# A change to a kernel

A Trainium2 kernel in Tile for eight cores. Each change is traced through the code before it is run; then its result is given, and at the end why.

## The inputs

From the reference program:

~~~python
kernel_name = 'mk_sandwich_d1_jaxref_r4_4d6cee'
~~~

The reference program's inputs, by name, type and shape, before any split over the cores:

~~~text
L0_attn_x: bfloat16 [8, 512, 256]
L0_attn_norm_w: bfloat16 [256]
L0_attn_norm_b: bfloat16 [256]
L0_attn_in_w: bfloat16 [1024, 256]
L0_attn_in_b: bfloat16 [1024]
L0_attn_conv_w: bfloat16 [512, 1, 4]
L0_attn_conv_b: bfloat16 [512]
L0_attn_xproj_w: bfloat16 [33, 512]
L0_attn_A_log: bfloat16 [16]
L0_attn_D: bfloat16 [512]
L0_attn_out_w: bfloat16 [256, 512]
L0_attn_out_b: bfloat16 [256]
L0_ffn_n1_w: bfloat16 [256]
L0_ffn_n2_w: bfloat16 [256]
L0_ffn_wq: bfloat16 [256, 256]
L0_ffn_wk: bfloat16 [256, 256]
L0_ffn_wv: bfloat16 [256, 256]
L0_ffn_wo: bfloat16 [256, 256]
L0_ffn_qn_w: bfloat16 [16]
L0_ffn_kn_w: bfloat16 [16]
L0_ffn_gate_w: bfloat16 [4, 256]
L0_ffn_e0_up: bfloat16 [512, 256]
L0_ffn_e0_down: bfloat16 [256, 512]
L0_ffn_e1_w1: bfloat16 [512, 256]
L0_ffn_e1_w2: bfloat16 [512, 256]
L0_ffn_e1_down: bfloat16 [256, 512]
L0_ffn_e2_l1: bfloat16 [512, 256]
L0_ffn_e2_l2: bfloat16 [512, 512]
L0_ffn_e2_l3: bfloat16 [512, 512]
L0_ffn_e2_l4: bfloat16 [256, 512]
L0_ffn_e3_down: bfloat16 [256, 256]
L0_ffn_e3_up: bfloat16 [512, 256]
L0_ffn_e3_out: bfloat16 [256, 512]
~~~

## The kernel

This version passes the check below.

~~~python
import concourse.bass as bass
import concourse.tile as tile
from concourse import mybir
from concourse.replica_groups import get_cc_xor_peer_info
ACT = mybir.ActivationFunctionType
ALU = mybir.AluOpType
F32 = mybir.dt.float32
F16 = mybir.dt.float16
BF16 = mybir.dt.bfloat16
AX = mybir.AxisListType
LN_EPS = 1e-5
RMS_EPS = 1.1920929e-07
FMAX = 3.0e38
def input_shard_spec():
    return {"L0_attn_x": (("core_a", "core_b", "hbm"), None, None)}
def kernel(tc, ins, outs):
    nc = tc.nc
    out = outs[0]
    v, s, g, pe, sp = nc.vector, nc.scalar, nc.gpsimd, nc.tensor, nc.sync
    I = {k.replace("L0_attn_", "a_").replace("L0_ffn_", "f_"): t[:] for k, t in ins.items()}
    from contextlib import ExitStack
    with ExitStack() as es:
        cst = es.enter_context(tc.sbuf_pool(name="cst", bufs=1))
        wk = es.enter_context(tc.sbuf_pool(name="wk", bufs=2))
        big = es.enter_context(tc.psum_pool(name="big", bufs=2))
        sm = es.enter_context(tc.psum_pool(name="sm", bufs=4))
        es.enter_context(tc.manual_schedule(engines={mybir.EngineType.Activation}))
        def C(shape, dt, name):
            return cst.tile(shape, dt, name=name)
        def W(shape, dt, name, bufs=2):
            return wk.tile(shape, dt, name=name, tag=name, bufs=bufs)
        def bigt(shape=(128, 4, 256)):
            return big.tile(list(shape), F32, name="bigp", tag="bigp")
        def smt(shape, dt=F32):
            return sm.tile(list(shape), dt, name="smp", tag="smp")
        def wload(key, name, O, nI, lo=0):
            t = C([128, nI, O], BF16, name)
            sp.dma_start_transpose(out=t[:], in_=I[key][lo:lo + O, :])
            return t
        s.preload_act_table(ACT.Silu)
        x_sb = C([128, 4, 256], BF16, "x_sb")
        xv = I["a_x"][0].rearrange("(t p) c -> p t c", p=128)
        sp.dma_start(out=x_sb[:, 0:2, :], in_=xv[:, 0:2, :])
        sp.dma_start(out=x_sb[:, 2:4, :], in_=xv[:, 2:4, :])
        in_wT = wload("a_in_w", "in_wT", 1024, 2)
        v1 = C([12, 128], BF16, "v1")
        v2 = C([12, 128], BF16, "v2")
        cw = C([4, 512], BF16, "cw")
        s.dma_start(out=v1[0:2, :], in_=I["a_norm_w"].rearrange("(n p) -> n p", p=128))
        s.dma_start(out=v1[2:4, :], in_=I["a_norm_b"].rearrange("(n p) -> n p", p=128))
        s.dma_start(out=v1[4:12, :], in_=I["a_in_b"].rearrange("(n p) -> n p", p=128))
        s.dma_start(out=cw[:], in_=I["a_conv_w"].rearrange("(n p) o k -> n (p o k)", p=128))
        s.dma_start(out=v2[0:4, :], in_=I["a_conv_b"].rearrange("(n p) -> n p", p=128))
        s.dma_start(out=v2[4:8, :], in_=I["a_D"].rearrange("(n p) -> n p", p=128))
        s.dma_start(out=v2[8:10, :], in_=I["f_n1_w"].rearrange("(n p) -> n p", p=128))
        s.dma_start(out=v2[10:12, :], in_=I["f_n2_w"].rearrange("(n p) -> n p", p=128))
        xp = C([16, 512], BF16, "xp")
        s.dma_start(out=xp[:], in_=I["a_xproj_w"][17:33, :])
        out_wT = wload("a_out_w", "out_wT", 256, 4)
        outb = C([1, 256], BF16, "outb")
        sp.dma_start(out=outb[:], in_=I["a_out_b"].unsqueeze(0))
        wqkv = C([128, 2, 768], BF16, "wqkv")
        for j, key in enumerate(("f_wq", "f_wk", "f_wv")):
            sp.dma_start_transpose(out=wqkv[:, :, 256 * j:256 * j + 256], in_=I[key])
        wrow = C([1, 2, 128], BF16, "wrow")
        sp.dma_start(out=wrow[:, 0, :].rearrange("o (a b) -> o a b", b=16), in_=I["f_qn_w"].unsqueeze(0).unsqueeze(0).broadcast_to([1, 8, 16]))
        sp.dma_start(out=wrow[:, 1, :].rearrange("o (a b) -> o a b", b=16), in_=I["f_kn_w"].unsqueeze(0).unsqueeze(0).broadcast_to([1, 8, 16]))
        woT = wload("f_wo", "woT", 192, 2, 64)
        gate = C([4, 256], BF16, "gate")
        sp.dma_start(out=gate[:], in_=I["f_gate_w"])
        w1T = wload("f_e1_w1", "w1T", 512, 2)
        w2T = wload("f_e1_w2", "w2T", 512, 2)
        l1T = wload("f_e2_l1", "l1T", 512, 2)
        e0uT = wload("f_e0_up", "e0uT", 512, 2)
        l2T = wload("f_e2_l2", "l2T", 512, 4)
        e3dnT = wload("f_e3_down", "e3dnT", 256, 2)
        l3T = wload("f_e2_l3", "l3T", 512, 4)
        e1dT = wload("f_e1_down", "e1dT", 192, 4, 64)
        e0dT = wload("f_e0_down", "e0dT", 192, 4, 64)
        e3uT = wload("f_e3_up", "e3uT", 512, 2)
        l4T = wload("f_e2_l4", "l4T", 192, 4, 64)
        e3oT = wload("f_e3_out", "e3oT", 192, 4, 64)
        zer = C([128, 512], BF16, "zer")
        g.memset(zer[:], 0.0)
        oneb = C([128, 128], BF16, "oneb")
        idb = C([128, 128], BF16, "idb")
        idh = C([128, 128], F16, "idh")
        g.memset(oneb[:], 1.0)
        for i_ in (idh, idb):
            g.affine_select(out=i_[:], in_=oneb[:], pattern=[[-1, 128]], compare_op=ALU.is_equal,
                            fill=0.0, base=0, channel_multiplier=1)
        def warm(n):
            ps = smt([128, 512])
            for _ in range(n):
                pe.matmul(ps[:], lhsT=zer[:, 0:128], rhs=zer[:], start=True, stop=True)
        warm(14)
        mh = C([128, 8], F32, "mh")
        g.memset(mh[:], -0.5)
        ee = C([128, 8], F32, "ee")
        g.memset(ee[:], 2.718281828459045)
        epsc = C([128, 1], F32, "epsc")
        g.memset(epsc[:], RMS_EPS)
        onesr = C([1, 128], BF16, "onesr")
        g.memset(onesr[:], 2.0)
        sixt = C([16, 128], BF16, "sixt")
        g.memset(sixt[:], 1.0 / 16)
        xiT = C([128, 4, 515], F16, "xiT")
        g.memset(xiT[:, :, 0:3], 0.0)
        vf = C([128, 24], F32, "vf")
        p = smt([128, 12], BF16)
        pe.transpose(out=p[:], in_=v1[:], identity=idb[0:12, 0:12])
        v.tensor_copy(out=vf[:, 0:12], in_=p[:])
        vg = C([128, 16], F32, "vg")
        p = smt([128, 28], BF16)
        cwv = cw[:].rearrange("n (p k) -> n p k", k=4)
        for k in range(4):
            pe.transpose(out=p[:, 12 + 4 * k:16 + 4 * k], in_=cwv[:, :, k], identity=idb[0:4, 0:4])
        pe.transpose(out=p[:, 0:12], in_=v2[:], identity=idb[0:12, 0:12])
        p_late = p
        OFF = {"norm_w": 0, "norm_b": 2, "in_b": 4, "conv_b": 12, "D": 16, "n1": 20, "n2": 22}
        def col(key, i):
            return vf[:, OFF[key] + i:OFF[key] + i + 1]
        dp1 = C([128, 4], F32, "dp1")
        dg = C([128, 4, 4, 128], F16, "dg")
        wc = C([128, 4, 128], F16, "wc")
        mw = C([128, 16], F32, "mw")
        gT = C([128, 2, 4], F16, "gT")
        va = C([128, 4, 16, 17], BF16, "va")
        def consts1():
            v.tensor_copy(out=vg[:], in_=p_late[:, 12:28])
            v.tensor_copy(out=vf[:, 12:24], in_=p_late[:, 0:12])
            for k in range(4):
                for n in range(4):
                    v.tensor_scalar(out=dg[:, k, n, :], in0=idh[:], scalar1=vg[:, 4 * k + n:4 * k + n + 1],
                                    scalar2=None, op0=ALU.mult)
            v.tensor_scalar(out=dp1[:], in0=vf[:, 16:20], scalar1=2.0, scalar2=1.0, op0=ALU.mult, op1=ALU.add)
        def consts2():
            ps = smt([128, 4, 128])
            for k in range(4):
                pe.matmul(ps[:, k, :], lhsT=xp[:, k * 128:(k + 1) * 128], rhs=sixt[:], start=True, stop=True)
            v.tensor_copy(out=wc[:], in_=ps[:])
        def consts3():
            wp = C([1, 128], F32, "wp")
            v.tensor_tensor(out=wp[:], in0=wrow[:, 0, :], in1=wrow[:, 1, :], op=ALU.mult)
            on1 = C([1, 16], F32, "on1")
            g.memset(on1[:], 1.0)
            ps = smt([128, 16])
            pe.matmul(ps[:], lhsT=wp[:], rhs=on1[:], start=True, stop=True)
            m1 = C([128, 2, 8], F32, "m1")
            m2 = C([128, 2, 8], F32, "m2")
            m3 = C([128, 2, 8], F32, "m3")
            g.memset(m1[:], 1.0)
            g.affine_select(out=m2[:], in_=m1[:], pattern=[[0, 2], [-16, 8]], compare_op=ALU.is_ge, fill=0.0,
                            base=0, channel_multiplier=1)
            g.affine_select(out=m3[:], in_=m2[:], pattern=[[0, 2], [16, 8]], compare_op=ALU.is_ge, fill=0.0,
                            base=15, channel_multiplier=-1)
            v.tensor_tensor(out=mw[:], in0=m3[:].rearrange("p a b -> p (a b)"), in1=ps[:], op=ALU.mult)
            g.memset(va[:, :, :, 16:17], 1.0)
        def consts4():
            pg = smt([128, 2, 4], BF16)
            for k in range(2):
                pe.transpose(out=pg[:, k, :], in_=gate[:, k * 128:(k + 1) * 128], identity=idb[0:4, 0:4])
            v.tensor_copy(out=gT[:], in_=pg[:])
        def pw(out_, in_, n):
            g.tensor_tensor(out=out_, in0=in_, in1=mh[:, 0:n], op=ALU.pow)
        rs1 = C([128, 4], F32, "rs1")
        vv = C([128, 4, 256], F16, "vv")
        xnT = C([128, 2, 512], F16, "xnT")
        def lnx(h):
            T = slice(2 * h, 2 * h + 2)
            N = slice(256 * h, 256 * h + 256)
            st = W([128, 2, 6], F32, "st")
            mv = W([128, 2, 2], F32, "mv")
            for t in range(2):
                v.bn_stats(out=st[:, t, :], in_=x_sb[:, 2 * h + t, :])
                v.bn_aggr(out=mv[:, t, :], in_=st[:, t, :])
            rr = W([128, 2, 2], F32, "rr")
            rv = W([128, 2], F32, "rv")
            v.tensor_scalar(out=rr[:, 1, :], in0=mv[:, :, 1], scalar1=1.0 + LN_EPS, scalar2=LN_EPS * LN_EPS,
                            op0=ALU.mult, op1=ALU.add)
            pw(rv[:], rr[:, 1, :], 2)
            v.tensor_scalar(out=rr[:, 0, :], in0=mv[:, :, 1], scalar1=LN_EPS, scalar2=0.25, op0=ALU.add, op1=ALU.mult)
            pw(rs1[:, T], rr[:, 0, :], 2)
            p = smt([128, 2, 2, 128], F16)
            for t in range(2):
                v.tensor_scalar(out=vv[:, 2 * h + t, :], in0=x_sb[:, 2 * h + t, :], scalar1=mv[:, t, 0:1],
                                scalar2=rv[:, t:t + 1], op0=ALU.subtract, op1=ALU.mult)
                for k in range(2):
                    pe.transpose(out=p[:, k, t, :], in_=vv[:, 2 * h + t, k * 128:(k + 1) * 128], identity=idh[:])
            for k in range(2):
                v.tensor_scalar(out=xnT[:, k, N], in0=p[:, k].rearrange("p a b -> p (a b)"),
                                scalar1=col("norm_w", k), scalar2=col("norm_b", k), op0=ALU.mult, op1=ALU.add)
        szT = C([128, 4, 512], F16, "szT")
        xcT = C([128, 4, 512], F16, "xcT")
        yT = C([128, 4, 512], F16, "yT")
        def inproj(h):
            N = slice(256 * h, 256 * h + 256)
            for half in range(2):
                ps = bigt()
                for m in range(4):
                    for k in range(2):
                        c0 = (4 * half + m) * 128
                        pe.matmul(ps[:, m, :], lhsT=in_wT[:, k, c0:c0 + 128], rhs=xnT[:, k, N], start=(k == 0), stop=(k == 1))
                    if half == 0:
                        v.tensor_scalar(out=xiT[:, m, 3 + 256 * h:259 + 256 * h], in0=ps[:, m, :], scalar1=col("in_b", m),
                                        scalar2=None, op0=ALU.add)
                    else:
                        s.activation(szT[:, m, N], ps[:, m, :], ACT.Silu, bias=col("in_b", 4 + m))
        def conv(h):
            N = slice(256 * h, 256 * h + 256)
            ps = bigt()
            for m in range(4):
                for k in range(4):
                    pe.matmul(ps[:, m, :], lhsT=dg[:, k, m, :], rhs=xiT[:, m, 256 * h + k:256 * h + k + 256],
                              start=(k == 0), stop=(k == 3))
                s.activation(xcT[:, m, N], ps[:, m, :], ACT.Silu, bias=col("conv_b", m))
        def gatey(h):
            N = slice(256 * h, 256 * h + 256)
            ps = smt([128, 256])
            for k in range(4):
                pe.matmul(ps[:], lhsT=wc[:, k, :], rhs=xcT[:, k, N], start=(k == 0), stop=(k == 3))
            th = W([128, 256], F16, "th")
            s.activation(th[:], ps[:], ACT.Tanh, scale=0.5)
            t1 = W([128, 4, 256], F16, "t1")
            for m in range(4):
                v.scalar_tensor_tensor(out=t1[:, m, :], in0=th[:], scalar=dp1[:, m:m + 1], in1=xcT[:, m, N],
                                       op0=ALU.add, op1=ALU.mult)
                v.tensor_tensor(out=yT[:, m, N], in0=t1[:, m, :], in1=szT[:, m, N], op=ALU.mult)
        x2 = C([128, 4, 256], F32, "x2")
        x3 = C([128, 4, 256], F32, "x3")
        cm = C([128, 4], F32, "cm")
        hT = C([128, 2, 512], F16, "hT")
        def outln(h):
            T = slice(2 * h, 2 * h + 2)
            r_sb = W([128, 2, 256], F32, "r_sb")
            st = W([128, 2, 6], F32, "st")
            mv = W([128, 2, 2], F32, "mv")
            ra = W([128, 2], F32, "ra")
            rsa = W([128, 2], F32, "rsa")
            for t in range(2):
                ps = smt([128, 256])
                tt = 2 * h + t
                for k in range(4):
                    pe.matmul(ps[:], lhsT=yT[:, k, tt * 128:(tt + 1) * 128], rhs=out_wT[:, k, :], start=(k == 0), stop=False)
                pe.matmul(ps[:], lhsT=onesr[:], rhs=outb[:], start=False, stop=True)
                v.scalar_tensor_tensor(out=r_sb[:, t, :], in0=x_sb[:, tt, :], scalar=rs1[:, tt:tt + 1], in1=ps[:],
                                       op0=ALU.mult, op1=ALU.add)
                v.bn_stats(out=st[:, t, :], in_=r_sb[:, t, :])
                v.bn_aggr(out=mv[:, t, :], in_=st[:, t, :])
            v.tensor_scalar(out=ra[:], in0=mv[:, :, 1], scalar1=4 * LN_EPS, scalar2=None, op0=ALU.add)
            pw(rsa[:], ra[:], 2)
            st3 = W([128, 2, 6], F32, "st3")
            mv3 = W([128, 2, 2], F32, "mv3")
            for t in range(2):
                tt = 2 * h + t
                v.scalar_tensor_tensor(out=x2[:, tt, :], in0=r_sb[:, t, :], scalar=rsa[:, t:t + 1], in1=x_sb[:, tt, :],
                                       op0=ALU.mult, op1=ALU.add)
                v.bn_stats(out=st3[:, t, :], in_=x2[:, tt, :])
                v.bn_aggr(out=mv3[:, t, :], in_=st3[:, t, :])
            rb = W([128, 2, 2], F32, "rb")
            rsb = W([128, 2, 2], F32, "rsb")
            v.tensor_scalar(out=rb[:, 1, :], in0=mv3[:, :, 1], scalar1=1.0 + RMS_EPS, scalar2=RMS_EPS * LN_EPS,
                            op0=ALU.mult, op1=ALU.add)
            pw(rsb[:, 1, :], rb[:, 1, :], 2)
            v.tensor_scalar(out=rb[:, 0, :], in0=mv3[:, :, 1], scalar1=LN_EPS, scalar2=None, op0=ALU.add)
            pw(rsb[:, 0, :], rb[:, 0, :], 2)
            hn = W([128, 2, 256], F16, "hn")
            p = smt([128, 2, 2, 128], F16)
            for t in range(2):
                tt = 2 * h + t
                v.tensor_scalar(out=hn[:, t, :], in0=x2[:, tt, :], scalar1=mv3[:, t, 0:1], scalar2=rsb[:, 1, t:t + 1],
                                op0=ALU.subtract, op1=ALU.mult)
                for k in range(2):
                    pe.transpose(out=p[:, k, t, :], in_=hn[:, t, k * 128:(k + 1) * 128], identity=idh[:])
            v.tensor_tensor(out=hT[:, :, 256 * h:256 * h + 256], in0=p[:].rearrange("p k a b -> p k (a b)"),
                            in1=vf[:, 20:22].unsqueeze(2).broadcast_to([128, 2, 256]), op=ALU.mult)
            nb = W([128, 2], F32, "nb")
            v.scalar_tensor_tensor(out=nb[:], in0=mv3[:, :, 0], scalar=-1.0, in1=rsb[:, 0, :], op0=ALU.mult, op1=ALU.mult)
            for t in range(2):
                s.activation(x3[:, 2 * h + t, :], x2[:, 2 * h + t, :], ACT.Identity, scale=rsb[:, 0, t:t + 1], bias=nb[:, t:t + 1])
            g.tensor_tensor(out=cm[:, T], in0=mv[:, :, 0], in1=rsa[:], op=ALU.mult)
        qT = C([128, 2, 512], F16, "qT")
        kTm = C([128, 16, 512], F16, "kTm")
        def qkv(h):
            N = slice(256 * h, 256 * h + 256)
            p = smt([128, 4, 2, 128], F16)
            for t in range(2):
                tt = 2 * h + t
                ps = bigt([128, 1024])
                for c0, w in ((0, 512), (512, 256)):
                    for k in range(2):
                        pe.matmul(ps[:, c0:c0 + w], lhsT=hT[:, k, tt * 128:(tt + 1) * 128], rhs=wqkv[:, k, c0:c0 + w],
                                  start=(k == 0), stop=(k == 1))
                sq = W([128, 512], F32, "sq")
                s.activation(sq[:], ps[:, 0:512], ACT.Square)
                ss = W([128, 32], F32, "ss")
                v.reduce_sum(out=ss[:], in_=sq[:].rearrange("p (a b) -> p a b", b=16), axis=AX.X)
                s.copy(out=va[:, tt, :, 0:16], in_=ps[:, 512:768].rearrange("p (h d) -> p h d", d=16))
                ln = W([128, 32], F32, "ln")
                s.activation(ln[:], ss[:], ACT.Ln, scale=1.0 / 16, bias=epsc[:])
                rs = W([128, 32], F32, "rs")
                s.activation(rs[:], ln[:], ACT.Exp, scale=-0.5)
                qk = W([128, 512], F16, "qk")
                v.tensor_tensor(out=qk[:].rearrange("p (a b) -> p a b", b=16), in0=ps[:, 0:512].rearrange("p (a b) -> p a b", b=16),
                                in1=rs[:].unsqueeze(2).broadcast_to([128, 32, 16]), op=ALU.mult)
                for b in range(4):
                    pe.transpose(out=p[:, b, t, :], in_=qk[:, b * 128:(b + 1) * 128], identity=idh[:])
            s.copy(out=qT[:, :, N], in_=p[:, 0:2].rearrange("p b t c -> p b (t c)"))
            kh = W([128, 2, 256], F16, "kh")
            v.tensor_copy(out=kh[:], in_=p[:, 2:4].rearrange("p b t c -> p b (t c)"))
            for hd in range(16):
                v.tensor_scalar(out=kTm[:, hd, N], in0=kh[:, hd // 8, :], scalar1=mw[:, hd:hd + 1], scalar2=None, op0=ALU.mult)
        def attn(h, av, heads_):
            if h == 0:
                plan = [(0, 0, 0, 256), (1, 1, 256, 128)]
                width, heads = 384, 2
            else:
                plan = [(0, 2, 0, 256), (1, 2, 256, 256), (2, 2, 512, 256), (3, 3, 768, 128)]
                width, heads = 896, 1
            for h0 in range(*heads_, heads):
                ps = bigt([128, 1024])
                pt = W([128, heads, width], BF16, f"pt{h}", 4)
                for hh in range(heads):
                    hd = h0 + hh
                    for kb, q0, c0, w in plan:
                        pe.matmul(ps[:, 512 * hh + c0:512 * hh + c0 + w], lhsT=kTm[:, hd, kb * 128:(kb + 1) * 128],
                                  rhs=qT[:, hd // 8, q0 * 128:q0 * 128 + w], start=True, stop=True)
                s.activation(pt[:], ps[:].rearrange("p (a b) -> p a b", a=heads)[:, :, 0:width], ACT.Exp, scale=0.25)
                if h == 0:
                    dg_ = [pt[:, :, 0:128], pt[:, :, 256:384]]
                else:
                    dg_ = [pt[:, :, 512:640], pt[:, :, 768:896]]
                for d_ in dg_:
                    g.affine_select(out=d_, in_=d_, pattern=[[0, heads], [1, 128]], compare_op=ALU.is_ge,
                                    fill=0.0, base=0, channel_multiplier=-1)
                for hh in range(heads):
                    hd = h0 + hh
                    for t in range(2):
                        tt = 2 * h + t
                        blks = [(kb, c0 + (tt - q0) * 128) for kb, q0, c0, w in plan if q0 <= tt]
                        for i, (kb, c0) in enumerate(blks):
                            pe.matmul(av[t][:, hd, :], lhsT=pt[:, hh, c0:c0 + 128], rhs=va[:, kb, hd, :],
                                      start=(i == 0), stop=(i == len(blks) - 1))
        xfT = C([128, 2, 512], F16, "xfT")
        def post(h, av):
            ao = W([128, 2, 256], F16, "ao")
            aoT = W([128, 2, 256], F16, "aoT")
            st = W([128, 2, 6], F32, "st5")
            mv = W([128, 2, 2], F32, "mv5")
            ms = W([128, 2], F32, "ms")
            rs = W([128, 2], F32, "rs5")
            p = smt([128, 2, 2, 128], F16)
            for t in range(2):
                rc = W([128, 16], F32, "rc")
                v.reciprocal(out=rc[:], in_=av[t][:, :, 16])
                v.tensor_tensor(out=ao[:, t, :].rearrange("p (h d) -> p h d", d=16), in0=av[t][:, :, 0:16],
                                in1=rc[:].unsqueeze(2).broadcast_to([128, 16, 16]), op=ALU.mult)
                for k in range(2):
                    pe.transpose(out=p[:, k, t, :], in_=ao[:, t, k * 128:(k + 1) * 128], identity=idh[:])
            v.tensor_copy(out=aoT[:], in_=p[:].rearrange("p k a b -> p k (a b)"))
            for t in range(2):
                tt = 2 * h + t
                ps = smt([128, 192])
                for k in range(2):
                    pe.matmul(ps[:], lhsT=aoT[:, k, t * 128:(t + 1) * 128], rhs=woT[:, k, :], start=(k == 0), stop=(k == 1))
                v.tensor_tensor(out=x3[:, tt, 64:256], in0=x3[:, tt, 64:256], in1=ps[:], op=ALU.add)
                v.bn_stats(out=st[:, t, :], in_=x3[:, tt, :])
                v.bn_aggr(out=mv[:, t, :], in_=st[:, t, :])
            v.tensor_tensor(out=ms[:], in0=mv[:, :, 0], in1=mv[:, :, 0], op=ALU.mult)
            v.scalar_tensor_tensor(out=ms[:], in0=ms[:], scalar=RMS_EPS, in1=mv[:, :, 1], op0=ALU.add, op1=ALU.add)
            pw(rs[:], ms[:], 2)
            xfh = W([128, 2, 256], F16, "xfh")
            p = smt([128, 2, 2, 128], F16)
            for t in range(2):
                tt = 2 * h + t
                v.tensor_scalar(out=xfh[:, t, :], in0=x3[:, tt, :], scalar1=rs[:, t:t + 1], scalar2=None, op0=ALU.mult)
                for k in range(2):
                    pe.transpose(out=p[:, k, t, :], in_=xfh[:, t, k * 128:(k + 1) * 128], identity=idh[:])
            v.tensor_tensor(out=xfT[:, :, 256 * h:256 * h + 256], in0=p[:].rearrange("p k a b -> p k (a b)"),
                            in1=vf[:, 22:24].unsqueeze(2).broadcast_to([128, 2, 256]), op=ALU.mult)
        tie = C([128, 2, 8], F32, "tie")
        g.memset(tie[:], -FMAX)
        for e in range(4):
            g.memset(tie[:, :, e:e + 1], -1e-30 * e)
        wts = C([128, 4, 4], F32, "wts")
        def router(h):
            ps = smt([128, 2, 4])
            for t in range(2):
                for k in range(2):
                    pe.matmul(ps[:, t, :], lhsT=xfT[:, k, (2 * h + t) * 128:(2 * h + t + 1) * 128], rhs=gT[:, k, :],
                              start=(k == 0), stop=(k == 1))
            lg = W([128, 2, 4], F32, "lg")
            v.tensor_scalar(out=lg[:], in0=ps[:], scalar1=FMAX, scalar2=-FMAX, op0=ALU.min, op1=ALU.max)
            sel = W([128, 2, 8], F32, "sel")
            g.memset(sel[:], -FMAX)
            v.tensor_tensor(out=sel[:, :, 0:4], in0=lg[:], in1=tie[:, :, 0:4], op=ALU.add)
            top = W([128, 2, 8], F32, "top")
            for t in range(2):
                v.max(out=top[:, t, :], in_=sel[:, t, :])
            el = W([128, 2, 4], F32, "el")
            v.tensor_tensor(out=el[:], in0=lg[:], in1=top[:, :, 0:1].broadcast_to([128, 2, 4]), op=ALU.subtract)
            ex = W([128, 2, 4], F32, "ex")
            g.tensor_tensor(out=ex[:].rearrange("p a b -> p (a b)"), in0=ee[:], in1=el[:].rearrange("p a b -> p (a b)"), op=ALU.pow)
            mk = W([128, 2, 4], F32, "mk")
            v.tensor_tensor(out=mk[:], in0=sel[:, :, 0:4], in1=top[:, :, 1:2].broadcast_to([128, 2, 4]), op=ALU.is_ge)
            me = W([128, 2, 4], F32, "me")
            v.tensor_tensor(out=me[:], in0=mk[:], in1=ex[:], op=ALU.mult)
            s1 = W([128, 2], F32, "s1")
            s2 = W([128, 2], F32, "s2")
            v.reduce_sum(out=s1[:], in_=ex[:], axis=AX.X)
            v.reduce_sum(out=s2[:], in_=me[:], axis=AX.X)
            v.scalar_tensor_tensor(out=s1[:], in0=s1[:], scalar=1e-8, in1=s2[:], op0=ALU.mult, op1=ALU.add)
            v.reciprocal(out=s2[:], in_=s1[:])
            v.tensor_tensor(out=wts[:, 2 * h:2 * h + 2, :], in0=me[:], in1=s2[:].unsqueeze(2).broadcast_to([128, 2, 4]), op=ALU.mult)
            v.tensor_scalar(out=wts[:, 2 * h:2 * h + 2, 1:2], in0=wts[:, 2 * h:2 * h + 2, 1:2], scalar1=0.5, scalar2=None, op0=ALU.mult)
        def upmm(wT_, src, nK, nM):
            ps = bigt()
            for m in range(nM):
                for k in range(nK):
                    pe.matmul(ps[:, m, :], lhsT=wT_[:, k, m * 128:(m + 1) * 128], rhs=src[:, k, :], start=(k == 0), stop=(k == nK - 1))
            return ps
        def up(wT_, src, nK, nM, name):
            ps = upmm(wT_, src, nK, nM)
            o = W([128, nM, 256], BF16, name)
            s.activation(o[:], ps[:, 0:nM, :], ACT.Gelu)
            return o
        def down(h, wT_, src, e):
            for t in range(2):
                tt = 2 * h + t
                ps = smt([128, 192])
                for k in range(4):
                    pe.matmul(ps[:], lhsT=src[:, k, t * 128:(t + 1) * 128], rhs=wT_[:, k, :], start=(k == 0), stop=(k == 3))
                v.scalar_tensor_tensor(out=x3[:, tt, 64:256], in0=ps[:], scalar=wts[:, tt, e:e + 1], in1=x3[:, tt, 64:256],
                                       op0=ALU.mult, op1=ALU.add)
        mid = {}
        def moe_a(h):
            xf = xfT[:, :, 256 * h:256 * h + 256]
            a1 = up(l1T, xf, 2, 4, "a1")
            ps1 = upmm(w1T, xf, 2, 4)
            th = W([128, 4, 256], F32, "thm", 1)
            s.activation(th[:], ps1[:], ACT.Tanh, scale=0.5)
            tm = W([128, 4, 256], F16, "tm")
            v.scalar_tensor_tensor(out=tm[:], in0=th[:], scalar=1.0, in1=ps1[:], op0=ALU.add, op1=ALU.mult)
            a2 = up(l2T, a1, 4, 4, "a2")
            ps2 = upmm(w2T, xf, 2, 4)
            h1 = W([128, 4, 256], BF16, "h1")
            v.tensor_tensor(out=h1[:], in0=tm[:], in1=ps2[:], op=ALU.mult)
            router(h)
            h0 = up(e0uT, xf, 2, 4, "h0")
            mid[h] = (h1, h0, a2)
        def moe_b(h):
            xf = xfT[:, :, 256 * h:256 * h + 256]
            h1, h0, a2 = mid[h]
            a3 = up(l3T, a2, 4, 4, "a3")
            b1 = up(e3dnT, xf, 2, 2, "b1")
            down(h, e1dT, h1, 1)
            b2 = up(e3uT, b1, 2, 4, "b2")
            down(h, e0dT, h0, 0)
            down(h, l4T, a3, 2)
            down(h, e3oT, b2, 3)
        PIECES = ((0, 2), (2, 1), (3, 1))
        ev = [C([128, 8, 256 * n], BF16, f"ev{i}") for i, (_, n) in enumerate(PIECES)]
        def fin(h):
            st = W([128, 2, 6], F32, "st4")
            mv = W([128, 2, 2], F32, "mv4")
            rf = W([128, 2], F32, "rf")
            rsf = W([128, 2], F32, "rsf")
            cf = W([128, 2], F32, "cf")
            tmp = W([128, 2, 256], F32, "tmp")
            for t in range(2):
                tt = 2 * h + t
                v.bn_stats(out=st[:, t, :], in_=x3[:, tt, :])
                v.bn_aggr(out=mv[:, t, :], in_=st[:, t, :])
                v.tensor_scalar(out=rf[:, t:t + 1], in0=mv[:, t, 1:2], scalar1=LN_EPS, scalar2=None, op0=ALU.add)
                pw(rsf[:, t:t + 1], rf[:, t:t + 1], 1)
                v.scalar_tensor_tensor(out=cf[:, t:t + 1], in0=mv[:, t, 0:1], scalar=rsf[:, t:t + 1], in1=cm[:, tt:tt + 1],
                                       op0=ALU.mult, op1=ALU.add)
                v.scalar_tensor_tensor(out=tmp[:, t, :], in0=x3[:, tt, :], scalar=rsf[:, t:t + 1], in1=x2[:, tt, :],
                                       op0=ALU.mult, op1=ALU.add)
                v.tensor_scalar(out=(ev[0][:, 0, t * 256:(t + 1) * 256] if h == 0 else ev[1 + t][:, 0, :]), in0=tmp[:, t, :], scalar1=cf[:, t:t + 1], scalar2=None, op0=ALU.subtract)
        def send(h, cc):
            for arm in tc.SwitchCoreId([mybir.EngineType.Pool], n=128):
                rank = arm.logical % 8
                if rank:
                    to = get_cc_xor_peer_info(arm.logical, rank)
                    cc.remote_dma(ev[h][:, rank, :], ev[h][:, 0, :], remote_sem=cc.sems[h], pid=to.peer_pid,
                                  routing_id=to.peer_routing_id, dma_engine_mask=to.peer_dma_mask)
                else:
                    cc.wait_entry_barrier(synchronizes=[ev[h][:]])
                    inc = sum(get_cc_xor_peer_info(arm.logical + r, r).peer_dma_mask.bit_count() for r in range(1, 8))
                    cc.wait_inc(cc.sems[h], inc, acquire=[ev[h][:]])
        def store(i):
            t0, n = PIECES[i]
            for t in range(n):
                sp.dma_start(out=out[:, (t0 + t) * 128:(t0 + t + 1) * 128, :].rearrange("r p c -> p r c"),
                             in_=ev[i][:, :, t * 256:(t + 1) * 256])
        lnx(0)
        lnx(1)
        consts1()
        inproj(0)
        conv(0)
        consts2()
        inproj(1)
        gatey(0)
        conv(1)
        consts3()
        gatey(1)
        s.preload_act_table_set("natural_log_exp_and_others")
        outln(0)
        consts4()
        qkv(0)
        outln(1)
        av0 = [smt([128, 16, 17]), smt([128, 16, 17])]
        attn(0, av0, (0, 10))
        qkv(1)
        attn(0, av0, (10, 16))
        post(0, av0)
        av1 = [smt([128, 16, 17]), smt([128, 16, 17])]
        attn(1, av1, (0, 16))
        post(1, av1)
        for e_ in ev:
            g.memset(e_[:], 0.0)
        with tc.collective(replica_groups=[list(range(8))], shared_outs=[e_[:] for e_ in ev], sems=3) as cc:
            moe_a(0)
            moe_b(0)
            fin(0)
            moe_a(1)
            send(0, cc)
            store(0)
            moe_b(1)
            fin(1)
            send(1, cc)
            store(1)
            send(2, cc)
            store(2)
~~~

## The check

Each version is built for the chip and then run in the instruction-level simulator with its race detector on. The run must end, and the outputs must be finite and agree with the reference within bounds. A version can fail by a data race, a semaphore race, a deadlock, NaN or inf, wrong values, a read of memory that it has not written, or a refusal by the build. The simulator fills memory that was never written with NaN and refuses most reads of bytes that still belong to an earlier tile. Tile gives a tile its slot at its first write; tiles of one tag take their slots in the order in which the code first writes them, while other ready work may be reordered; a deadlock over slots is found when the kernel is built.

## Change 1, to the kernel above

~~~diff
--- before.py
+++ after.py
@@ -23,7 +23,8 @@
         cst = es.enter_context(tc.sbuf_pool(name="cst", bufs=1))
         wk = es.enter_context(tc.sbuf_pool(name="wk", bufs=2))
         big = es.enter_context(tc.psum_pool(name="big", bufs=2))
-        sm = es.enter_context(tc.psum_pool(name="sm", bufs=4))
+        sm = es.enter_context(tc.psum_pool(name="sm", bufs=2))
+        avp = es.enter_context(tc.psum_pool(name="avp", bufs=2))
         es.enter_context(tc.manual_schedule(engines={mybir.EngineType.Activation}))
         def C(shape, dt, name):
             return cst.tile(shape, dt, name=name)
@@ -33,6 +34,8 @@
             return big.tile(list(shape), F32, name="bigp", tag="bigp")
         def smt(shape, dt=F32):
             return sm.tile(list(shape), dt, name="smp", tag="smp")
+        def avt(shape, dt=F32):
+            return avp.tile(list(shape), dt, name="avq", tag="avq")
         def wload(key, name, O, nI, lo=0):
             t = C([128, nI, O], BF16, name)
             sp.dma_start_transpose(out=t[:], in_=I[key][lo:lo + O, :])
@@ -111,12 +114,7 @@
         pe.transpose(out=p[:], in_=v1[:], identity=idb[0:12, 0:12])
         v.tensor_copy(out=vf[:, 0:12], in_=p[:])
         vg = C([128, 16], F32, "vg")
-        p = smt([128, 28], BF16)
         cwv = cw[:].rearrange("n (p k) -> n p k", k=4)
-        for k in range(4):
-            pe.transpose(out=p[:, 12 + 4 * k:16 + 4 * k], in_=cwv[:, :, k], identity=idb[0:4, 0:4])
-        pe.transpose(out=p[:, 0:12], in_=v2[:], identity=idb[0:12, 0:12])
-        p_late = p
         OFF = {"norm_w": 0, "norm_b": 2, "in_b": 4, "conv_b": 12, "D": 16, "n1": 20, "n2": 22}
         def col(key, i):
             return vf[:, OFF[key] + i:OFF[key] + i + 1]
@@ -127,12 +125,16 @@
         gT = C([128, 2, 4], F16, "gT")
         va = C([128, 4, 16, 17], BF16, "va")
         def consts1():
-            v.tensor_copy(out=vg[:], in_=p_late[:, 12:28])
-            v.tensor_copy(out=vf[:, 12:24], in_=p_late[:, 0:12])
+            p = smt([128, 28], BF16)
+            for k in range(4):
+                pe.transpose(out=p[:, 12 + 4 * k:16 + 4 * k], in_=cwv[:, :, k], identity=idb[0:4, 0:4])
+            pe.transpose(out=p[:, 0:12], in_=v2[:], identity=idb[0:12, 0:12])
+            v.tensor_copy(out=vg[:], in_=p[:, 12:28])
+            v.tensor_copy(out=vf[:, 12:24], in_=p[:, 0:12])
             for k in range(4):
                 for n in range(4):
-                    v.tensor_scalar(out=dg[:, k, n, :], in0=idh[:], scalar1=vg[:, 4 * k + n:4 * k + n + 1],
-                                    scalar2=None, op0=ALU.mult)
+                    (v if k < 2 else g).tensor_scalar(out=dg[:, k, n, :], in0=idh[:], scalar1=vg[:, 4 * k + n:4 * k + n + 1],
+                                                      scalar2=None, op0=ALU.mult)
             v.tensor_scalar(out=dp1[:], in0=vf[:, 16:20], scalar1=2.0, scalar2=1.0, op0=ALU.mult, op1=ALU.add)
         def consts2():
             ps = smt([128, 4, 128])
@@ -166,6 +168,7 @@
         rs1 = C([128, 4], F32, "rs1")
         vv = C([128, 4, 256], F16, "vv")
         xnT = C([128, 2, 512], F16, "xnT")
+        dr = C([128, 4, 128], F16, "dr")
         def lnx(h):
             T = slice(2 * h, 2 * h + 2)
             N = slice(256 * h, 256 * h + 256)
@@ -201,11 +204,14 @@
                     for k in range(2):
                         c0 = (4 * half + m) * 128
                         pe.matmul(ps[:, m, :], lhsT=in_wT[:, k, c0:c0 + 128], rhs=xnT[:, k, N], start=(k == 0), stop=(k == 1))
-                    if half == 0:
-                        v.tensor_scalar(out=xiT[:, m, 3 + 256 * h:259 + 256 * h], in0=ps[:, m, :], scalar1=col("in_b", m),
-                                        scalar2=None, op0=ALU.add)
-                    else:
+                if half == 0:
+                    v.tensor_tensor(out=xiT[:, :, 3 + 256 * h:259 + 256 * h], in0=ps[:],
+                                    in1=vf[:, 4:8].unsqueeze(2).broadcast_to([128, 4, 256]), op=ALU.add)
+                else:
+                    for m in range(4):
                         s.activation(szT[:, m, N], ps[:, m, :], ACT.Silu, bias=col("in_b", 4 + m))
+            for t in (2 * h, 2 * h + 1):
+                v.tensor_scalar(out=dr[:, t, :], in0=idh[:], scalar1=rs1[:, t:t + 1], scalar2=None, op0=ALU.mult)
         def conv(h):
             N = slice(256 * h, 256 * h + 256)
             ps = bigt()
@@ -213,6 +219,7 @@
                 for k in range(4):
                     pe.matmul(ps[:, m, :], lhsT=dg[:, k, m, :], rhs=xiT[:, m, 256 * h + k:256 * h + k + 256],
                               start=(k == 0), stop=(k == 3))
+            for m in range(4):
                 s.activation(xcT[:, m, N], ps[:, m, :], ACT.Silu, bias=col("conv_b", m))
         def gatey(h):
             N = slice(256 * h, 256 * h + 256)
@@ -221,39 +228,44 @@
                 pe.matmul(ps[:], lhsT=wc[:, k, :], rhs=xcT[:, k, N], start=(k == 0), stop=(k == 3))
             th = W([128, 256], F16, "th")
             s.activation(th[:], ps[:], ACT.Tanh, scale=0.5)
-            t1 = W([128, 4, 256], F16, "t1")
+            xs = W([128, 4, 256], F16, "xs")
+            v.tensor_tensor(out=xs[:], in0=xcT[:, :, N], in1=szT[:, :, N], op=ALU.mult)
             for m in range(4):
-                v.scalar_tensor_tensor(out=t1[:, m, :], in0=th[:], scalar=dp1[:, m:m + 1], in1=xcT[:, m, N],
+                v.scalar_tensor_tensor(out=yT[:, m, N], in0=th[:], scalar=dp1[:, m:m + 1], in1=xs[:, m, :],
                                        op0=ALU.add, op1=ALU.mult)
-                v.tensor_tensor(out=yT[:, m, N], in0=t1[:, m, :], in1=szT[:, m, N], op=ALU.mult)
         x2 = C([128, 4, 256], F32, "x2")
         x3 = C([128, 4, 256], F32, "x3")
         cm = C([128, 4], F32, "cm")
         hT = C([128, 2, 512], F16, "hT")
+        held = {}
+        def u2(h):
+            rsb, nb = held[h]
+            for t in range(2):
+                s.activation(x3[:, 2 * h + t, :], x2[:, 2 * h + t, :], ACT.Identity, scale=rsb[:, 0, t:t + 1], bias=nb[:, 0, t:t + 1])
         def outln(h):
             T = slice(2 * h, 2 * h + 2)
-            r_sb = W([128, 2, 256], F32, "r_sb")
             st = W([128, 2, 6], F32, "st")
             mv = W([128, 2, 2], F32, "mv")
             ra = W([128, 2], F32, "ra")
             rsa = W([128, 2], F32, "rsa")
-            for t in range(2):
-                ps = smt([128, 256])
-                tt = 2 * h + t
+            rps = []
+            for t in range(2):
+                ps = avt([128, 256])
+                tt = 2 * h + t
+                pe.matmul(ps[:], lhsT=onesr[:], rhs=outb[:], start=True, stop=False)
+                pe.matmul(ps[:], lhsT=dr[:, tt, :], rhs=x_sb[:, tt, :], start=False, stop=False)
                 for k in range(4):
-                    pe.matmul(ps[:], lhsT=yT[:, k, tt * 128:(tt + 1) * 128], rhs=out_wT[:, k, :], start=(k == 0), stop=False)
-                pe.matmul(ps[:], lhsT=onesr[:], rhs=outb[:], start=False, stop=True)
-                v.scalar_tensor_tensor(out=r_sb[:, t, :], in0=x_sb[:, tt, :], scalar=rs1[:, tt:tt + 1], in1=ps[:],
-                                       op0=ALU.mult, op1=ALU.add)
-                v.bn_stats(out=st[:, t, :], in_=r_sb[:, t, :])
+                    pe.matmul(ps[:], lhsT=yT[:, k, tt * 128:(tt + 1) * 128], rhs=out_wT[:, k, :], start=False, stop=(k == 3))
+                v.bn_stats(out=st[:, t, :], in_=ps[:])
                 v.bn_aggr(out=mv[:, t, :], in_=st[:, t, :])
+                rps.append(ps)
             v.tensor_scalar(out=ra[:], in0=mv[:, :, 1], scalar1=4 * LN_EPS, scalar2=None, op0=ALU.add)
             pw(rsa[:], ra[:], 2)
             st3 = W([128, 2, 6], F32, "st3")
             mv3 = W([128, 2, 2], F32, "mv3")
             for t in range(2):
                 tt = 2 * h + t
-                v.scalar_tensor_tensor(out=x2[:, tt, :], in0=r_sb[:, t, :], scalar=rsa[:, t:t + 1], in1=x_sb[:, tt, :],
+                v.scalar_tensor_tensor(out=x2[:, tt, :], in0=rps[t][:], scalar=rsa[:, t:t + 1], in1=x_sb[:, tt, :],
                                        op0=ALU.mult, op1=ALU.add)
                 v.bn_stats(out=st3[:, t, :], in_=x2[:, tt, :])
                 v.bn_aggr(out=mv3[:, t, :], in_=st3[:, t, :])
@@ -264,20 +276,19 @@
             pw(rsb[:, 1, :], rb[:, 1, :], 2)
             v.tensor_scalar(out=rb[:, 0, :], in0=mv3[:, :, 1], scalar1=LN_EPS, scalar2=None, op0=ALU.add)
             pw(rsb[:, 0, :], rb[:, 0, :], 2)
+            nb = W([128, 2, 2], F32, "nb")
+            v.scalar_tensor_tensor(out=nb[:, 1, :], in0=mv3[:, :, 0], scalar=-1.0, in1=rsb[:, 1, :], op0=ALU.mult, op1=ALU.mult)
             hn = W([128, 2, 256], F16, "hn")
             p = smt([128, 2, 2, 128], F16)
             for t in range(2):
                 tt = 2 * h + t
-                v.tensor_scalar(out=hn[:, t, :], in0=x2[:, tt, :], scalar1=mv3[:, t, 0:1], scalar2=rsb[:, 1, t:t + 1],
-                                op0=ALU.subtract, op1=ALU.mult)
+                s.activation(hn[:, t, :], x2[:, tt, :], ACT.Identity, scale=rsb[:, 1, t:t + 1], bias=nb[:, 1, t:t + 1])
                 for k in range(2):
                     pe.transpose(out=p[:, k, t, :], in_=hn[:, t, k * 128:(k + 1) * 128], identity=idh[:])
             v.tensor_tensor(out=hT[:, :, 256 * h:256 * h + 256], in0=p[:].rearrange("p k a b -> p k (a b)"),
                             in1=vf[:, 20:22].unsqueeze(2).broadcast_to([128, 2, 256]), op=ALU.mult)
-            nb = W([128, 2], F32, "nb")
-            v.scalar_tensor_tensor(out=nb[:], in0=mv3[:, :, 0], scalar=-1.0, in1=rsb[:, 0, :], op0=ALU.mult, op1=ALU.mult)
-            for t in range(2):
-                s.activation(x3[:, 2 * h + t, :], x2[:, 2 * h + t, :], ACT.Identity, scale=rsb[:, 0, t:t + 1], bias=nb[:, t:t + 1])
+            v.scalar_tensor_tensor(out=nb[:, 0, :], in0=mv3[:, :, 0], scalar=-1.0, in1=rsb[:, 0, :], op0=ALU.mult, op1=ALU.mult)
+            held[h] = (rsb, nb)
             g.tensor_tensor(out=cm[:, T], in0=mv[:, :, 0], in1=rsa[:], op=ALU.mult)
         qT = C([128, 2, 512], F16, "qT")
         kTm = C([128, 16, 512], F16, "kTm")
@@ -309,22 +320,34 @@
             kh = W([128, 2, 256], F16, "kh")
             v.tensor_copy(out=kh[:], in_=p[:, 2:4].rearrange("p b t c -> p b (t c)"))
             for hd in range(16):
-                v.tensor_scalar(out=kTm[:, hd, N], in0=kh[:, hd // 8, :], scalar1=mw[:, hd:hd + 1], scalar2=None, op0=ALU.mult)
-        def attn(h, av, heads_):
+                if hd % 3 == 2:
+                    s.activation(kTm[:, hd, N], kh[:, hd // 8, :], ACT.Copy, scale=mw[:, hd:hd + 1])
+                else:
+                    v.tensor_scalar(out=kTm[:, hd, N], in0=kh[:, hd // 8, :], scalar1=mw[:, hd:hd + 1], scalar2=None, op0=ALU.mult)
+        def attn(h, av, between={}):
             if h == 0:
                 plan = [(0, 0, 0, 256), (1, 1, 256, 128)]
                 width, heads = 384, 2
             else:
                 plan = [(0, 2, 0, 256), (1, 2, 256, 256), (2, 2, 512, 256), (3, 3, 768, 128)]
                 width, heads = 896, 1
-            for h0 in range(*heads_, heads):
+            n = 16 // heads
+            sps = {}
+            def scores(i):
                 ps = bigt([128, 1024])
-                pt = W([128, heads, width], BF16, f"pt{h}", 4)
                 for hh in range(heads):
-                    hd = h0 + hh
+                    hd = i * heads + hh
                     for kb, q0, c0, w in plan:
                         pe.matmul(ps[:, 512 * hh + c0:512 * hh + c0 + w], lhsT=kTm[:, hd, kb * 128:(kb + 1) * 128],
                                   rhs=qT[:, hd // 8, q0 * 128:q0 * 128 + w], start=True, stop=True)
+                sps[i] = ps
+            scores(0)
+            scores(1)
+            for i in range(n):
+                if i in between:
+                    between[i]()
+                ps = sps.pop(i)
+                pt = W([128, heads, width], BF16, f"pt{h}", 4)
                 s.activation(pt[:], ps[:].rearrange("p (a b) -> p a b", a=heads)[:, :, 0:width], ACT.Exp, scale=0.25)
                 if h == 0:
                     dg_ = [pt[:, :, 0:128], pt[:, :, 256:384]]
@@ -333,14 +356,16 @@
                 for d_ in dg_:
                     g.affine_select(out=d_, in_=d_, pattern=[[0, heads], [1, 128]], compare_op=ALU.is_ge,
                                     fill=0.0, base=0, channel_multiplier=-1)
+                if i + 2 < n:
+                    scores(i + 2)
                 for hh in range(heads):
-                    hd = h0 + hh
+                    hd = i * heads + hh
                     for t in range(2):
                         tt = 2 * h + t
                         blks = [(kb, c0 + (tt - q0) * 128) for kb, q0, c0, w in plan if q0 <= tt]
-                        for i, (kb, c0) in enumerate(blks):
+                        for j, (kb, c0) in enumerate(blks):
                             pe.matmul(av[t][:, hd, :], lhsT=pt[:, hh, c0:c0 + 128], rhs=va[:, kb, hd, :],
-                                      start=(i == 0), stop=(i == len(blks) - 1))
+                                      start=(j == 0), stop=(j == len(blks) - 1))
         xfT = C([128, 2, 512], F16, "xfT")
         def post(h, av):
             ao = W([128, 2, 256], F16, "ao")
@@ -427,7 +452,7 @@
         def down(h, wT_, src, e):
             for t in range(2):
                 tt = 2 * h + t
-                ps = smt([128, 192])
+                ps = avt([128, 192])
                 for k in range(4):
                     pe.matmul(ps[:], lhsT=src[:, k, t * 128:(t + 1) * 128], rhs=wT_[:, k, :], start=(k == 0), stop=(k == 3))
                 v.scalar_tensor_tensor(out=x3[:, tt, 64:256], in0=ps[:], scalar=wts[:, tt, e:e + 1], in1=x3[:, tt, 64:256],
@@ -496,30 +521,34 @@
                              in_=ev[i][:, :, t * 256:(t + 1) * 256])
         lnx(0)
         lnx(1)
+        inproj(0)
         consts1()
-        inproj(0)
         conv(0)
+        inproj(1)
         consts2()
-        inproj(1)
         gatey(0)
         conv(1)
+        gatey(1)
         consts3()
-        gatey(1)
         s.preload_act_table_set("natural_log_exp_and_others")
         outln(0)
         consts4()
         qkv(0)
-        outln(1)
-        av0 = [smt([128, 16, 17]), smt([128, 16, 17])]
-        attn(0, av0, (0, 10))
-        qkv(1)
-        attn(0, av0, (10, 16))
+        u2(0)
+        av0 = [avt([128, 16, 17]), avt([128, 16, 17])]
+        def b0():
+            outln(1)
+        def b1():
+            qkv(1)
+            u2(1)
+        attn(0, av0, {2: b0, 5: b1})
         post(0, av0)
-        av1 = [smt([128, 16, 17]), smt([128, 16, 17])]
-        attn(1, av1, (0, 16))
+        av1 = [avt([128, 16, 17]), avt([128, 16, 17])]
+        attn(1, av1)
         post(1, av1)
         for e_ in ev:
-            g.memset(e_[:], 0.0)
+            for c0 in range(0, e_.shape[2], 64):
+                g.memset(e_[:, :, c0:c0 + 64], 0.0)
         with tc.collective(replica_groups=[list(range(8))], shared_outs=[e_[:] for e_ in ev], sems=3) as cc:
             moe_a(0)
             moe_b(0)
~~~

### Trace

1. The hunks in order.
   - Pool `sm` goes from 4 to 2 slots. A new pool `avp` has 2 slots with tag `avq`, served by `avt`.
   - The `p_late` transposes move into `consts1`, and half of the `dg` writes go to `g`.
   - New `dr` [128,4,128] F16 is written in `inproj`. The `xiT` write becomes one `tensor_tensor` over `ps`.
   - The `conv` activations move after all the matmuls. `gatey` multiplies by `szT` first, through `xs`.
   - `outln` accumulates bias, residual and projection in an `avt` tile, and `hn` moves to the Activation engine. The `x3` activation moves into `u2` through `held`.
   - A third of the `kTm` writes go to `s`.
   - `attn` is software pipelined two `scores` ahead and runs callbacks from `between`.
   - `down` uses `avt`.
   - The driver order changes: `outln(1)` runs at i=2 and `qkv(1)`, `u2(1)` at i=5 of `attn(0)`. The `ev` memsets are cut into 64 columns.

2. PSUM space. `bigp` is [128,4,256] F32, 4096 bytes, so 2 banks, times 2 slots is 4 banks. `smp` takes 2 banks. The widest `avq` tile is [128,16,17] F32, 1088 bytes, one bank, times 2 slots is 2 banks. The sum is 8 of the 8 banks, so it fits exactly.

3. Is the moved `consts1` read before it is written? `inproj(0)` reads `col("in_b", ...)`, columns 4 to 11 of `vf`. These come from `v.tensor_copy(out=vf[:, 0:12], in_=p[:])`, which stays ahead. `conv(0)` reads `dg` and `col("conv_b", m)` at columns 12 to 15, and `consts1()` is called before `conv(0)`. `cwv` stays outside the function and is visible inside it. `g.tensor_scalar` has `idh`, `vg` and `dg`, all in SBUF, so the rule that GpSimd has no PSUM access is not touched.

4. The wide `xiT` write: `in0=ps[:]` is [128,4,256], `vf[:, 4:8]` broadcasts to [128,4,256], and the output slice has 256 columns. There is one PSUM input and one SBUF input, which the two-PSUM-input limit allows. Values match the per-m form.

5. `gatey`: (th + dp1)·(xc·sz) equals the old (th + dp1)·xc·sz up to rounding. `gatey(0)` reads `wc`, written by `consts2()` just before it.

6. The residual in `outln`. `dr` is the diagonal of `rs1`, so `dr.T @ x_sb` gives rs1·x per row. The group is six matmuls: the bias with `start=True`, `dr` in the middle, and k=3 with `stop=True`. Each `rps` tile has its own bank, so no second start clears it. `dr[:, t]` for all four t is written by `inproj(0)` and `inproj(1)` before `outln(0)`. The product and the sum are the same formula.

7. `hn` on the Activation engine: x2·rsb + nb with nb = −mean·rsb equals (x2 − mean)·rsb. `nb[:, 1, :]` is written before it and `nb[:, 0, :]` before `held[h]` is used by `u2`. The values hold.

8. The slots of `avq`. `outln(0)` takes two slots for its two `rps` tiles and frees them after the `x2` operations. `av0 = [avt(...), avt(...)]` gets its slots at first write, `pe.matmul(av[t][:, hd, :], ...)`, in trip i=0 of `attn(0)`. At i=0 with heads=2, hd=0, t=0 writes av0[0] and t=1 writes av0[1], so both slots belong to `av0`. The last reads of `av0` are `v.reciprocal(out=rc[:], in_=av[t][:, :, 16])` and the multiply after it, in `post(0, av0)`.

9. Trip i=2 runs `b0`, so `outln(1)` writes `ps = avt([128, 256])`. Both slots are held. Can `av0` be released without `outln(1)`? Release needs `post(0)`, which needs the matmuls of all 16 heads, hence the `pt` of trips 2 to 7, hence the Exp activations of those trips.

10. Those Exps run on the Activation engine, under `tc.manual_schedule(engines={mybir.EngineType.Activation})`, so that engine keeps the written order. In trip 2 the order is `between[i]()` first, then `s.activation(pt[:], ...)`. `outln(1)` contains `s.activation(hn[:, t, :], x2[:, tt, :], ...)`, and `x2` comes from `rps[t]`. So Exp(2) stands behind `hn`, `hn` waits for `x2`, `x2` for `rps`, `rps` for an `avq` slot, and the slot for heads 4 to 15, which need Exp(2) onward. The cycle closes. Could the tensor engine write `rps` before `av0`? Tiles of one tag are first written in code order, and `av0` stands two trips earlier, so no.

11. Does the old kernel avoid this cycle? It called `outln(1)` before `attn(0)` wrote `av0`, and `sm` had 4 slots. Both conditions are gone.

12. Trip i=5, `b1`. Before it, `scores(0)` and `scores(1)` run, then `scores(i + 2)` in trips 0 to 4, which brings tiles up to 6. `scores(5)` and `scores(6)` hold both `bigp` slots, because Exp(4) released the slot that `scores(6)` took. `qkv(1)` then calls `ps = bigt([128, 1024])`, whose first write needs Exp(5) to release a slot. Exp(5) follows `b1()` on the ordered Activation queue, behind `s.activation(sq[:], ps[:, 0:512], ACT.Square)`, which reads that `ps`. This is a second, independent cycle.

13. The remaining places. In `attn(1)` there is no callback; `av1` follows the reads of `post(0)`, so its two slots come free. In `post`, the `p` tile and the `ps` [128,192] share two `smp` slots with each other in turn, and the first `p` ends at the copy to `aoT`. `down` uses `avt` after `post(1)` has read `av1`. The `ev` memsets cover 512 as 8×64 and 256 as 4×64 columns, so nothing is left unwritten.

14. Weighing: the `avq` cycle comes first in program order and the `bigp` cycle behind it. Both hold on every schedule, since they rest on tag order and on the fixed Activation order. No value fault was found before them, and the slot cycle should be found while the kernel is being built. The forecast is a deadlock at the `rps` tiles of `outln(1)`.

Verdict before the run: it deadlocks (chance of passing: 3 in 100).

### Result

The version deadlocked.

~~~text
concourse.bass_interp.DeadlockException: Deadlock detected!
Tile avq_608 (needed by I-609, InstMatmult from kernel.py::255) is waiting for a slot of tag 'avq' (without tag= or offset=, a tile's tag is its name) of pool 'avp' (bufs=2); all of that tag's slots are held by avq_562, avq_563.
Tile bigp_659 (needed by I-660, InstMatmult from kernel.py::341) is waiting for a slot of tag 'bigp' (without tag= or offset=, a tile's tag is its name) of pool 'big' (bufs=2); all of that tag's slots are held by bigp_578, bigp_593.
If the tiles on a line above must be live at the same time, raise bufs= for their tag or give some of them another tag.
Core 0, ins I-610, InstMatmult from kernel.py::256 deadlocked waiting for instruction I-609, InstMatmult from kernel.py::255 to start in instruction I-610
Core 0, ins I-611, InstMatmult from kernel.py::258 deadlocked waiting for instruction I-610, InstMatmult from kernel.py::256 to start in instruction I-611
Core 0, ins I-612, InstMatmult from kernel.py::258 deadlocked waiting for instruction I-611, InstMatmult from kernel.py::258 to start in instruction I-612
Core 0, ins I-613, InstMatmult from kernel.py::258 deadlocked waiting for instruction I-612, InstMatmult from kernel.py::258 to start in instruction I-613
Core 0, ins I-615, InstBNStats from kernel.py::259 deadlocked waiting for instruction I-614, InstMatmult from kernel.py::258 to complete in instruction I-615
Core 0, ins I-616, InstBNStatsAggregate from kernel.py::260 deadlocked waiting for instruction I-615, InstBNStats from kernel.py::259 to complete in instruction I-616
Core 0, ins I-618, InstMatmult from kernel.py::255 deadlocked waiting for instruction I-609, InstMatmult from kernel.py::255 to start in instruction I-618
Core 0, ins I-619, InstMatmult from kernel.py::256 deadlocked waiting for instruction I-618, InstMatmult from kernel.py::255 to start in instruction I-619
[cut]
~~~

## Trying a fix

Steps 9 and 10 found it: `avq_608` is an `rps` tile of `outln(1)`, and `avq_562`, `avq_563` are `av0`. `bigp_659` likely is `scores(4)`, stalled behind that cycle. Step 12's cycle is separate, so `rps` needs another tag and `b1` a place after Exp(5).

~~~diff
--- before.py
+++ after.py
@@ -251,5 +251,5 @@
             rps = []
             for t in range(2):
-                ps = avt([128, 256])
+                ps = smt([128, 256])
                 tt = 2 * h + t
                 pe.matmul(ps[:], lhsT=onesr[:], rhs=outb[:], start=True, stop=False)
@@ -345,6 +345,4 @@
             scores(1)
             for i in range(n):
-                if i in between:
-                    between[i]()
                 ps = sps.pop(i)
                 pt = W([128, heads, width], BF16, f"pt{h}", 4)
@@ -357,4 +355,6 @@
                     g.affine_select(out=d_, in_=d_, pattern=[[0, heads], [1, 128]], compare_op=ALU.is_ge,
                                     fill=0.0, base=0, channel_multiplier=-1)
+                if i in between:
+                    between[i]()
                 if i + 2 < n:
                     scores(i + 2)
~~~

Both `rps` tiles fit the two `smp` slots, and their last reads, the `x2` operations, precede the first write of `p`. After Exp(5) one `bigp` slot serves both `qkv(1)` tiles in turn, then `scores(7)`, while `scores(6)` keeps the other. PSUM stays at 8 banks. The hidden risks are the F16 rounding of `rs1` in `dr` and a race or value fault that the deadlock kept from running; both look small. Chance of passing: 86 in 100.

The patched version passed the check.

The run confirms that both edits together remove the deadlock, but neither was tested alone and the patched version was not run on a chip. The patch cures the fault. The callbacks start after their trip's Exp, with one `scores` tile ahead instead of two, and `rps` shares `smp`. For h=0 `avt` could stay. The try's reading of `bigp_659` was marked likely; the message supports it, since by the line numbers of the patch's hunks `kernel.py::341` is the matmul in `scores`.

## Why change 1 failed

By the code and the message, a slot stays held until its tile's last reader, and the Activation order is fixed. An Activation instruction written before Exp(i) must therefore not depend on a slot whose release waits for Exp(i). For `bigp`, the kernel before the change was protected because `qkv(1)` ran between two `attn` calls. No `scores` tile was computed ahead there, so each one's Exp already stood in front of `qkv(1)`.

On a chip. The build stops while the instructions are being ordered, so no program exists and nothing reaches a chip.

The trace in hindsight. The forecast was right. Steps 8 to 10 decided it and hold: `av0` keeps both slots, and the fixed Activation order puts Exp(2) behind `hn`.

Recounted: two heads a trip give 8 trips, so trips 2 to 7 cover heads 4 to 15. PSUM is 4 + 2 + 2 = 8 banks. The message's `bigp` line is, by the count of tiles, not step 12's cycle: its tile comes from `scores`, stuck as a consequence. Step 12's own cycle follows from the code and was not isolated by a run, since the patched version mends both at once.

To carry over. When a change inserts work through a callback into a pipelined loop, list which tiles of each tag are live at that trip and check whether the inserted work that a fixed-order engine waits for needs a slot whose release depends, directly or through other engines, on later instructions of that engine.
